# A change to a kernel

A Trainium2 kernel in raw Bass. Each change is traced through the code before it is run; then its result is given, and at the end why.

## The inputs

From the reference program:

~~~python
kernel_name = 'mk_xattn_ffn_d4_seqx_r8_9a5f14'
~~~

The reference program's inputs, by name, type and shape:

~~~text
x: float32 [32, 64, 256]
ctx_2048: float32 [32, 64, 256]
L0_xattn_gamma: float32 []
L0_ffn_gate_w: float32 [704, 256]
L0_ffn_up_w: float32 [704, 256]
L0_ffn_down_w: float32 [256, 704]
L0_ffn_gate_s: float32 [704]
L0_ffn_up_s: float32 [704]
L0_ffn_down_s: float32 [256]
L1_xattn_Wq: float32 [256, 256]
L1_xattn_bq: float32 [256]
L1_xattn_Wkv: float32 [256, 512]
L1_xattn_bkv: float32 [512]
L1_xattn_Wp: float32 [256, 256]
L1_xattn_bp: float32 [256]
L1_ffn_wq: float32 [256, 2048]
L1_ffn_bq: float32 [2048]
L1_ffn_wk: float32 [256, 2048]
L1_ffn_bk: float32 [2048]
L1_ffn_wv: float32 [256, 2048]
L1_ffn_bv: float32 [2048]
L1_ffn_wo: float32 [2048, 256]
L1_ffn_bo: float32 [256]
L1_ffn_ln1_w: float32 [256]
L1_ffn_ln1_b: float32 [256]
L1_ffn_ln2_w: float32 [256]
L1_ffn_ln2_b: float32 [256]
L1_ffn_w_gate: float32 [256, 4]
L1_ffn_we1: float32 [4, 256, 256]
L1_ffn_be1: float32 [4, 256]
L1_ffn_we2: float32 [4, 256, 256]
L1_ffn_be2: float32 [4, 256]
L2_xattn_w_in: float32 [192, 64]
L2_xattn_b_in: float32 [192]
L2_xattn_w_out: float32 [64, 64]
L2_xattn_b_out: float32 [64]
L2_xattn_w_ct: float32 [64, 64]
L2_xattn_b_ct: float32 [64]
L2_ffn_w1: float32 [1024, 256]
L2_ffn_g1: float32 [256]
L2_ffn_w2: float32 [1024, 256]
L2_ffn_g2: float32 [256]
L2_ffn_w3: float32 [256, 1024]
L2_ffn_g3: float32 [1024]
L3_ffn_gate_w: float32 [8, 256]
L3_ffn_w_gate: float32 [8, 256, 176]
L3_ffn_w_up: float32 [8, 256, 176]
L3_ffn_w_down: float32 [8, 176, 256]
L3_ffn_sw_gate: float32 [256, 352]
L3_ffn_sw_up: float32 [256, 352]
L3_ffn_sw_down: float32 [352, 256]
~~~

## The kernel

This version passes the check below. Parts that the changes do not touch are left out, as marked.

~~~python
from contextlib import ExitStack
import concourse.bass as bass
from concourse import mybir
F32 = mybir.dt.float32
BF16 = mybir.dt.bfloat16
I16 = mybir.dt.int16
ALU = mybir.AluOpType
ACT = mybir.ActivationFunctionType
AX = mybir.AxisListType
P = 128
NB, S, D = 32, 64, 256
N_TOK = NB * S
NT = N_TOK // P
DC = D // P
BANK = 512
NBLK = N_TOK // BANK
TPB = BANK // P
EPS_LN = 1e-5
ROUND = 12582912.0
LN255 = 5.541263545158426
class Program:
    ENGINES = ("tensor", "vector", "scalar", "gpsimd", "sync")
    def __init__(self, nc, ctx):
# ... lines 24 to 27 left out
        self.done = {e: ctx.enter_context(nc.semaphore(f"done_{e}")) for e in self.ENGINES[:4]}
        self.count = {}
        self.dma_sems = {}
    def _wait(self, engine, waits):
        stack = list(waits)
        while stack:
# ... lines 34 to 40 left out
            if self.waited[engine].get(name, 0) < value:
                self.waited[engine][name] = value
                self.queue[engine].append(lambda e, s=sem, v=value: e.wait_ge(s, v))
    def run(self, engine, emit, *waits, signal=True):
        self._wait(engine, waits)
# ... lines 46 to 49 left out
        sem = self.done[engine]
        self.count[name] = self.count.get(name, 0) + 1
        self.queue[engine].append(lambda e: emit(e).then_inc(sem, 1))
        return (name, sem, self.count[name])
    def pe(self, emit, *waits, signal=False):
        return self.run("tensor", emit, *waits, signal=signal)
    def dve(self, emit, *waits):
        return self.run("vector", emit, *waits)
    def act(self, emit, *waits):
        return self.run("scalar", emit, *waits)
    def pool(self, emit, *waits):
        return self.run("gpsimd", emit, self.here("gpsimd"), *waits)
    def dma(self, name, out, in_, *waits, queue="sync"):
        if name not in self.dma_sems:
            self.dma_sems[name] = self.ctx.enter_context(self.nc.semaphore(f"dma_{name}"))
        sem = self.dma_sems[name]
        self._wait(queue, waits)
        self.count[name] = self.count.get(name, 0) + 16
        self.queue[queue].append(lambda e: e.dma_start(out, in_).then_inc(sem, 16))
        return (name, sem, self.count[name])
    def here(self, engine):
        name = f"done_{engine}"
        return (name, self.done[engine], self.count[name]) if self.count.get(name) else None
    def everything(self):
        tokens = [(f"done_{e}", s, self.count[f"done_{e}"]) for e, s in self.done.items()
                  if self.count.get(f"done_{e}")]
        return tokens + [(n, s, self.count[n]) for n, s in self.dma_sems.items()]
    def barrier(self):
        for engine in self.ENGINES:
            self._wait(engine, self.everything())
# ... lines 80 to 90 left out
class Ring:
    def __init__(self, views):
        self.slots = [[v, []] for v in views]
        self.n = 0
    def take(self):
        slot = self.slots[self.n % len(self.slots)]
        self.n += 1
        free, slot[1] = slot[1], []
        return slot, free
def build(nc, A, out, upto=8, start=0):
    outer = ExitStack()
    with outer:
        p = Program(nc, outer)
        def sbuf(ctx, name, shape, dt=F32):
            return ctx.enter_context(nc.sbuf_tensor(name, shape, dt))[:]
        psum = outer.enter_context(nc.psum_tensor("psum", [P, 8 * BANK], F32))[:]
        def bank(i, n=1):
            return psum[:, i * BANK:(i + n) * BANK]
        x = sbuf(outer, "x_res", [P, NT, D])
        ctx_nat = sbuf(outer, "ctx_nat", [P, NT, D])
        ident = sbuf(outer, "ident", [P, P])
        ident_b = sbuf(outer, "ident_b", [P, P], BF16)
        ones = sbuf(outer, "ones", [P, P])
        stats = sbuf(outer, "ln_stats", [P, NT, 6])
# ... lines 115 to 140 stand in the diff
            evac_turn[0] += 1
            if evac_turn[0] % 2:
                return p.act(lambda e: e.copy(dst, src), *waits)
            return p.dve(lambda e: e.tensor_copy(dst, src), *waits)
        def transpose_all(src, src_ready, dst, ring, n_chunks=DC, idt=None, cast=None, affine=None):
            idt = ident if idt is None else idt
            done = []
            for b in range(NBLK):
                toks = []
                for c in range(n_chunks):
                    slot, free = ring.take()
                    view = slot[0][:, 0:BANK] if cast is None else slot[0].bitcast(BF16)[:, 0:BANK]
                    for i in range(TPB):
                        t = b * TPB + i
                        last = p.pe(lambda e, t=t, c=c, i=i, view=view: e.transpose(
                            view[:, i * P:(i + 1) * P], src[:, t, c * P:(c + 1) * P], idt),
                            free, src_ready[t], ident_ready, signal=(i == TPB - 1))
                    read = view if cast is None else slot[0].bitcast(cast)[:, 0:BANK]
                    to = dst[:, c, b * BANK:(b + 1) * BANK]
                    if affine is None:
                        ev = evacuate(to, read, last)
                    else:
                        w_col, b_col, col_in = affine
                        ev = p.act(lambda e, to=to, read=read, c=c: e.activation(
                            to, read, ACT.Identity, scale=w_col[:, c:c + 1], bias=b_col[:, c:c + 1]),
                            last, col_in)
                    slot[1] = [ev]
                    toks.append(ev)
                done.append(toks)
            return done
        def split3(src, parts, tmp, *waits):
            a = p.dve(lambda e: e.tensor_copy(parts[0], src), p.here("vector"), *waits)
            a = p.dve(lambda e: e.tensor_tensor(tmp, src, parts[0], ALU.subtract), a)
# ... lines 174 to 218 stand in the diff
                        st = p.dma(f"parts_out{i}{side}", parts_dram[side, t].rearrange("a p d -> p a d"),
                                   parts[i][side], ready[side])
# ... lines 221 to 233 stand in the diff
                        m = p.pe(lambda e, o=o, h=h: e.matmul(
                            o, q_stack[0:MAX_ROW, j, h * P:(h + 1) * P], k_stack[0:MAX_ROW, j, :],
                            start=True, stop=band is None), free, state[t]["loads"],
                            signal=(band is None and h == 1))
                        if band is not None:
                            m = p.pe(lambda e, o=o, h=h: e.matmul(
                                o, ident_b, band[:, h, :], start=False, stop=True),
                                signal=(h == 1))
                    mx = p.dve(lambda e: e.tensor_reduce(
                        nmax[i][:, 2 * j:2 * j + 2], slot[0].rearrange("p (h l) -> p h l", h=2),
                        AX.X, ALU.max, negate=True), m, nmax_free[i])
                    slot[1] = [mx]
                    state[t]["mx"] = mx
# ... lines 247 to 254 stand in the diff
                        m = p.pe(lambda e, a=a: e.transpose(v[:, a * P:(a + 1) * P], np_[:, a, :], ident_b),
                                 free, s, signal=(a == 2))
                    ev = p.dve(lambda e: e.tensor_copy(nt_.rearrange("r a q -> r (a q)"), v), m, nmax_free[i])
                    slot[1] = [ev]
# ... lines 259 to 336 stand in the diff
            for i in range(4):
                last = p.dve(lambda e, i=i: e.tensor_copy(
                    vtm[:, :, :, i, i * HD8:(i + 1) * HD8], v[:, :, :, i, :]), *waits)
            return last
        def layer_0():
# ... lines 342 to 386 stand in the diff
            row = sbuf(ctx_, name, [P, n])
            return row, p.dma(name, row, vec.partition_broadcast(P))
        def loaded(ctx_, name, shape, view):
            buf = sbuf(ctx_, name, shape)
            return buf, p.dma(name, buf, view)
        def wide_ffn(tag, n_rows, ups, down_w, w_in, yT, yT_ready, hidden, finish, routing=None):
            n_tiles = -(-n_rows // P)
            rows = [min(P, n_rows - P * i) for i in range(n_tiles)]
            with ExitStack() as c:
                hT = [sbuf(c, f"{tag}_hT{i}", [P, n_tiles, BANK]) for i in range(2)]
                up_ring = Ring([bank(i) for i in range(6)])
                out_ring = Ring([bank(6), bank(7)])
                h_free = [[], []]
                state = {}
                def up(b):
                    toks = []
                    for i in range(n_tiles):
                        got = []
                        for w in ups:
                            slot, free = up_ring.take()
                            for ch in range(DC):
                                last = p.pe(lambda e, ch=ch, s=slot, w=w, i=i: e.matmul(
                                    s[0][0:rows[i], :], w[:, ch, i * P:i * P + rows[i]],
# ... lines 410 to 412 left out
                            got.append((slot, last))
                        if routing is not None:
                            selector, combT, comb_ready = routing
                            slot, free = up_ring.take()
                            last = p.pe(lambda e, s=slot, i=i: e.matmul(
                                s[0][0:rows[i], :], selector[:, i * P:i * P + rows[i]],
                                combT[:, b * BANK:(b + 1) * BANK], start=True, stop=True),
                                free, comb_ready, signal=True)
                            got.append((slot, last))
                        toks.append(hidden(b, i, rows[i], got, hT[b % 2], h_free[b % 2]))
                    state[b] = toks
                def down(b):
                    for i in range(TPB):
                        t = b * TPB + i
                        slot, free = out_ring.take()
                        for k in range(n_tiles):
                            last = p.pe(lambda e, k=k, i=i, s=slot: e.matmul(
                                s[0][:, 0:D], hT[b % 2][0:rows[k], k, i * P:(i + 1) * P],
                                down_w[0:rows[k], k, :], start=(k == 0), stop=(k == n_tiles - 1)),
                                free, state[b][k], w_in, signal=(k == n_tiles - 1))
                        x_ready[t] = finish(t, slot, last)
# ... lines 434 to 439 left out
            p.barrier()
        def norm_transposed(c, tag, src, src_ready, affine=None):
            yT = sbuf(c, f"{tag}_yT", [P, DC, N_TOK])
            with ExitStack() as c2:
                y = sbuf(c2, f"{tag}_y", [P, NT, D])
                y_ready = layernorm(src, src_ready, y)
                ready = transpose_all(y, y_ready, yT, Ring([bank(i) for i in range(8)]), affine=affine)
                p.barrier()
            return yT, ready
        def route(c, tag, logits, E, softmax_again, *waits):
            pr = sbuf(c, f"{tag}_pr", [P, NT, E])
# ... lines 451 to 455 left out
            a = p.dve(lambda e: e.tensor_reduce(one, logits, AX.X, ALU.max), *waits)
# ... lines 457 to 485 left out
        def routing_stack(c, tag, comb, comb_ready, E, n_rows, selector_dram, always=0):
# ... lines 487 to 489 left out
            with ExitStack() as c2:
                sel32, s_in = loaded(c2, f"{tag}_sel32", [K, n_rows], selector_dram)
                split = sbuf(c2, f"{tag}_split", [P, NT, 3, PART_ROWS], BF16)
                tmp = sbuf(c2, f"{tag}_ctmp", [P, NT, E])
# ... lines 494 to 498 left out
                ring = Ring([bank(0), bank(1)])
                for b in range(NT // 8):
# ... lines 501 to 507 left out
                    done = p.dve(lambda e, b=b, vb=vb: e.tensor_copy(
                        combT[:, b * 8 * P:(b + 1) * 8 * P], vb[0:K, :]), m)
                    slot[1] = [done]
                p.barrier()
            return selector, combT, [done, s_done]
        INTER = A["l1_gate_wT"].shape[1]
        def layer_1():
            with ExitStack() as c:
# ... lines 516 to 525 left out
                def l1_hidden(b, i, r, got, hT, h_free):
                    gate, up_ = got
                    sl, free = silu_buf.take()
                    a = p.act(lambda e: e.activation(sl[0][0:r], gate[0][0][0:r, :], ACT.Silu,
                                                     scale=sc[0:r, 0, i:i + 1]), gate[1], free, s_in)
# ... lines 531 to 549 left out
        NH, HD = 16, 16
        HALF = N_TOK // 2
        def layer_2():
            with ExitStack() as c:
# ... lines 554 to 562 left out
                with ExitStack() as c2:
                    y = sbuf(c2, "l2_y", [P, NT, D])
                    y_ready = layernorm(x, x_ready, y)
# ... lines 566 to 573 left out
                    bv_in = p.dma("l2_bv", bv_col, A["w_l2_bv"])
                    ring = Ring([bank(i) for i in range(8)])
# ... lines 576 to 581 left out
                    for ch in range(DC):
                        evs = []
                        for b in range(NBLK):
# ... lines 585 to 590 left out
                            ev = p.act(lambda e, ch=ch, b=b, s=slot: e.activation(
                                vT[:, ch, b * BANK:(b + 1) * BANK], s[0], ACT.Identity,
                                bias=bv_col[:, ch:ch + 1]), m, bv_in)
# ... lines 594 to 684 left out
                p.barrier()
# ... lines 686 to 796 left out
                p.barrier()
# ... lines 798 to 827 left out
            p.barrier()
# ... lines 829 to 836 left out
        def layer_3_attention(h3, h3_ready):
            H3, HD3, HALF3 = 16, 128, 64
            with ExitStack() as c:
# ... lines 840 to 851 left out
                bv_row, bv_in = broadcast_row(c, "l3_bv", A["L1_ffn_bv"], H3 * HD3)
# ... lines 853 to 883 left out
                def project(b, h):
                    got = {}
                    for s_, bias in (("q", bq), ("k", bk)):
# ... lines 887 to 893 left out
                        bc, bfree = by_cos.take()
                        out_, ofree = rot[s_].take()
                        for lo in (0, HALF3):
                            hi = HALF3 - lo
                            a1 = p.act(lambda e, lo=lo, hi=hi, s=slot, sw=sw, bias=bias: e.activation(
                                sw[0][hi:hi + HALF3], s[0][lo:lo + HALF3], ACT.Identity,
                                bias=bias[lo:lo + HALF3, h:h + 1]), m, sfree, cols_in)
# ... lines 901 to 941 left out
                def attend3(n):
# ... lines 943 to 950 left out
                    pt, pfree = pT.take()
                    ev = p.act(lambda e: e.copy(pt[0], slot[0]), m, pfree)
                    slot[1] = [ev]
                    v_, v_toks = st3[n]["v"]
                    slot2, free2 = att_ring.take()
                    for i in range(TPB):
                        m = p.pe(lambda e, i=i: e.matmul(
                            slot2[0][:, i * P:(i + 1) * P], v_[0][:, i, (h % 4) * HD3:(h % 4 + 1) * HD3],
                            pt[0][:, i * P:(i + 1) * P], start=True, stop=True),
                            free2, ev, v_toks, signal=(i == TPB - 1))
# ... lines 961 to 963 left out
                    ev = p.act(lambda e: e.copy(o_[0], slot2[0]), m, ofree)
# ... lines 965 to 1003 left out
            p.barrier()
        def layer_3_mixture(h3, h3_ready):
            with ExitStack() as c:
# ... lines 1007 to 1011 left out
                cols, cols_in = loaded(c, "l3_cols_b", list(A["w_l3_cols"].shape), A["w_l3_cols"])
                be1 = cols[:, 40:48]
                be2_row, be2_in = broadcast_row(c, "l3_be2", A["w_l3_be2"], E3 * D)
                yT, yT_ready = norm_transposed(c, "l3b", h3, h3_ready, affine=(cols[:, 4:6], cols[:, 6:8], cols_in))
                logits = bank(0)[:, 0:NT * E3].rearrange("p (t e) -> p t e", e=E3)
# ... lines 1017 to 1024 left out
                def l3_hidden(b, i, r, got, hT, h_free):
                    up_, weight = got
                    sl, free = act_buf.take()
                    a = p.act(lambda e: e.activation(sl[0], up_[0][0], ACT.Gelu, bias=be1[:, i:i + 1]),
                              up_[1], free, cols_in)
# ... lines 1030 to 1035 left out
                def l3_finish(t, slot, last):
                    a = p.pool(lambda e: e.tensor_tensor(x[:, t, :], x[:, t, :], h3[:, t, :], ALU.add),
                               h3_ready[t])
                    a = p.dve(lambda e: e.tensor_tensor(x[:, t, :], x[:, t, :], slot[0][:, 0:D], ALU.add), a, last)
                    slot[1] = [a]
                    for e_ in range(E3):
                        a = p.dve(lambda e, e_=e_: e.scalar_tensor_tensor(
                            x[:, t, :], be2_row[:, e_ * D:(e_ + 1) * D], comb[:, t, e_:e_ + 1], x[:, t, :],
                            ALU.mult, ALU.add), a, be2_in)
                    return a
                wide_ffn("l3", E3 * I3, [we1], we2, [w1_in, w2_in], yT, yT_ready, l3_hidden, l3_finish, routing)
        if start <= 3 < upto:
            layer_3()
        def layer_4():
            with ExitStack() as c:
                y = sbuf(c, "l4_y", [P, NT, D])
                bd, bd_in = loaded(c, "l4_bd", [P, 5, P], A["w_l4_bd"])
                cols, cols_in = loaded(c, "l4_cols", [P, 4], A["w_l4_cols"])
                bv_row, bv_in = broadcast_row(c, "l4_bv", A["w_l4_bv"], P)
# ... lines 1055 to 1078 stand in the diff
                            s[0][:, h * P:(h + 1) * P], y[:, t, h * P:(h + 1) * P], bd[:, 2, :],
                            start=True, stop=True), sfree, signal=(h == 1))
                    v = slot[0][:, 0:D].rearrange("p (c g i d) -> p c g i d", c=2, g=4, i=4)
                    r = bv_row.rearrange("p (g i d) -> p g i d", g=4, i=4)
# ... lines 1083 to 1111 stand in the diff
            H5 = A["w_l5_w1T"].shape[1]
            HC = H5 // P
            with ExitStack() as c:
                wq5 = [sbuf(c, f"l5_wq{i}", [P, DC, H5] if i < 2 else [P, HC, D], BF16) for i in range(3)]
                consts5 = sbuf(c, "l5_consts", [P, 3, 6])
                g_row = [broadcast_row(c, f"l5_g{i + 1}", A[f"L2_ffn_g{i + 1}"], D if i < 2 else H5)
                         for i in range(3)]
                ring = Ring([bank(i) for i in range(8)])
                with ExitStack() as c2:
                    for i in range(3):
# ... lines 1122 to 1125 left out
                        a = p.dve(lambda e, k=k, f=flat: e.tensor_reduce(
                            k[:, 0:1], f, AX.X, ALU.add, apply_absolute_value=True), w_in)
                        slot, free = ring.take()
# ... lines 1129 to 1133 left out
                        a1 = p.dve(lambda e, k=k: e.tensor_scalar(k[:, 2:3], k[:, 1:2], 1e-8, None, ALU.add), a)
                        a1 = p.dve(lambda e, k=k: e.reciprocal(k[:, 2:3], k[:, 2:3]), a1)
                        a2 = p.dve(lambda e, k=k: e.tensor_scalar(k[:, 3:4], k[:, 1:2], -1.0, 1.0,
                                                                  ALU.mult, ALU.add), a)
                        a2 = p.dve(lambda e, k=k: e.reciprocal(k[:, 3:4], k[:, 3:4]), a2)
                        a2 = p.dve(lambda e, k=k: e.tensor_scalar(k[:, 4:5], k[:, 1:2], 1.0, None, ALU.add), a2)
                        a2 = p.dve(lambda e, k=k: e.tensor_tensor(k[:, 4:5], k[:, 4:5], k[:, 3:4], ALU.mult), a2)
                        t_ = p.act(lambda e, f=flat, k=k: e.activation(f, f, ACT.Tanh, scale=k[:, 2:3]), a1)
                        l_ = p.act(lambda e, k=k: e.activation(k[:, 5:6], k[:, 4:5], ACT.Ln), a2)
                        p.dve(lambda e, k=k: e.tensor_scalar(k[:, 5:6], k[:, 5:6], 0.5, None, ALU.mult), l_)
                        a = p.dve(lambda e, f=flat: e.tensor_scalar(f, f, ROUND, -ROUND, ALU.add, ALU.add), t_)
                        w_ready = p.dve(lambda e, i=i, f=flat: e.tensor_copy(
                            wq5[i].rearrange("p c h -> p (c h)"), f), a)
                    p.barrier()
# ... lines 1148 to 1153 left out
                with ExitStack() as c2:
# ... lines 1155 to 1157 left out
                    y_ready = layernorm(x, x_ready, y)
                    for t in range(NT):
                        a = p.act(lambda e, t=t: e.activation(z[0][:, t, :], y[:, t, :], ACT.Square,
                                                              accum_out=ss[:, t:t + 1]), y_ready[t])
# ... lines 1162 to 1184 left out
                    p.barrier()
# ... lines 1186 to 1210 left out
                p.barrier()
# ... lines 1212 to 1218 left out
                for t in range(NT):
# ... lines 1220 to 1241 left out
                    ev = p.act(lambda e, s=slot, hq=hq: e.copy(
# ... lines 1243 to 1245 left out
                    for k in range(HC):
                        m = p.pe(lambda e, k=k, s=slot, hq=hq: e.matmul(
                            s[0][:, 0:D], hq[0][:, k, :], wq5[2][:, k, :], start=(k == 0), stop=(k == HC - 1)),
                            free, ev, signal=(k == HC - 1))
# ... lines 1250 to 1254 left out
            p.barrier()
        if start <= 5 < upto:
            layer_5()
        def layer_6():
            with ExitStack() as c:
                y = sbuf(c, "l6_y", [P, NT, D])
                y_ready = layernorm(x, x_ready, y)
                vT6 = Ring([sbuf(c, f"l6_vT{i}", [P, DC, P]) for i in range(2)])
                score6 = Ring([sbuf(c, f"l6_score{i}", [P, DC, D]) for i in range(3)])
                ring = Ring([bank(i) for i in range(6)])
                o_ring = Ring([bank(6), bank(7)])
                for t in range(NT):
                    slot, free = ring.take()
                    for ch in range(DC):
                        m = p.pe(lambda e, t=t, ch=ch, s=slot: e.transpose(
                            s[0][:, ch * P:(ch + 1) * P], ctx_nat[:, t, ch * P:(ch + 1) * P], ident),
                            free, ctx_in, ident_in, signal=(ch == 1))
# ... lines 1272 to 1299 left out
            p.barrier()
# ... lines 1301 to 1343 left out
        def store_all():
            for t in range(NT):
                out_sem.append(p.dma("out", out.rearrange("b s d -> (b s) d")[t * P:(t + 1) * P, :],
# ... lines 1347 to 1364 left out
    ch = np.arange(D)
    band = np.where(np.abs(ch[:, None] - ch[None, :]) <= 64, 0.0, -3e38).astype(np.float32)
    band = np.ascontiguousarray(band.reshape(2, P, D).transpose(1, 0, 2))
# ... lines 1368 to 1389 left out
    cols = [columns(a.pop("L1_ffn_" + n)) for n in ("ln1_w", "ln1_b", "ln2_w", "ln2_b", "bq", "bk")]
# ... lines 1391 to 1404 left out
    cols = [b_in[0:S], b_in[S:2 * S], a.pop("L2_xattn_b_out"), a.pop("L2_xattn_b_ct")]
# ... lines 1406 to 1429 left out
~~~

## The check

Each version is built for the chip and then run in the instruction-level simulator with its race detector on. The run must end, and the outputs must be finite and agree with the reference within bounds. A version can fail by a data race, a semaphore race, a deadlock, NaN or inf, wrong values, a read of memory that it has not written, or a refusal by the build. The simulator fills memory that was never written with NaN and refuses most reads of bytes that still belong to an earlier tile.

## Change 1, to the kernel above

~~~diff
--- before.py
+++ after.py
@@ -115,26 +115,42 @@
         moments = sbuf(outer, "ln_moments", [P, NT, 2])
         std = sbuf(outer, "ln_std", [P, NT])
         rstd = sbuf(outer, "ln_rstd", [P, NT])
-        x_in = p.dma("x_in", x, A["x"].rearrange("b s d -> (b s) d").rearrange("(t p) d -> p t d", p=P))
-        ctx_in = p.dma("ctx_in", ctx_nat,
-                       A["ctx_2048"].rearrange("b s d -> (b s) d").rearrange("(t p) d -> p t d", p=P))
+        LOAD = 4
+        x_ready, ctx_ready = [], []
+        for name, dst, ready in (("x", x, x_ready), ("ctx_2048", ctx_nat, ctx_ready)):
+            rows = A[name].rearrange("b s d -> (b s) d").rearrange("(t p) d -> p t d", p=P)
+            for g in range(0, NT, LOAD):
+                ready += [p.dma(f"{name}_in{g}", dst[:, g:g + LOAD], rows[:, g:g + LOAD])] * LOAD
+        ctx_in = list(ctx_ready)
         ident_in = p.dma("ident_in", ident, A["c_ident"])
         ident_ready = p.dve(lambda e: e.tensor_copy(ident_b, ident), ident_in)
         ones_ready = p.pool(lambda e: e.memset(ones, 1.0))
-        x_ready = [x_in] * NT
-        def layernorm(src, src_ready, dst):
-            for t in range(NT):
-                s = p.dve(lambda e, t=t: e.bn_stats(stats[:, t, :], src[:, t, :]), src_ready[t])
-            for t in range(NT):
-                m = p.dve(lambda e, t=t: e.bn_aggr(moments[:, t, :], stats[:, t, :]), s)
-            v = p.dve(lambda e: e.tensor_scalar(std, moments[:, :, 1], EPS_LN, None, ALU.add), m)
-            v = p.act(lambda e: e.activation(std, std, ACT.Sqrt), v)
-            v = p.dve(lambda e: e.reciprocal(rstd, std), v)
+        def layernorm(src, src_ready, dst, gain=1.0):
+            GROUP = 4
             done = []
-            for t in range(NT):
-                done.append(p.dve(lambda e, t=t: e.tensor_scalar(
-                    dst[:, t, :], src[:, t, :], moments[:, t, 0:1], rstd[:, t:t + 1],
-                    ALU.subtract, ALU.mult), v))
+            pending = None
+            for g in range(0, NT + GROUP, GROUP):
+                if g < NT:
+                    for t in range(g, g + GROUP):
+                        s = p.dve(lambda e, t=t: e.bn_stats(stats[:, t, :], src[:, t, :]), src_ready[t])
+                    for t in range(g, g + GROUP):
+                        m = p.dve(lambda e, t=t: e.bn_aggr(moments[:, t, :], stats[:, t, :]), s)
+                    v = p.dve(lambda e, g=g: e.tensor_scalar(
+                        std[:, g:g + GROUP], moments[:, g:g + GROUP, 1], EPS_LN, None, ALU.add), m)
+                    v = p.act(lambda e, g=g: e.activation(
+                        std[:, g:g + GROUP], std[:, g:g + GROUP], ACT.Sqrt), v)
+                    new = (g, v)
+                if pending is not None:
+                    h, v = pending
+                    v = p.dve(lambda e, h=h: e.reciprocal(rstd[:, h:h + GROUP], std[:, h:h + GROUP]), v)
+                    if gain != 1.0:
+                        v = p.dve(lambda e, h=h: e.tensor_scalar(
+                            rstd[:, h:h + GROUP], rstd[:, h:h + GROUP], gain, None, ALU.mult), v)
+                    for t in range(h, h + GROUP):
+                        done.append(p.dve(lambda e, t=t: e.tensor_scalar(
+                            dst[:, t, :], src[:, t, :], moments[:, t, 0:1], rstd[:, t:t + 1],
+                            ALU.subtract, ALU.mult), v))
+                pending = new
             return done
         evac_turn = [0]
         def evacuate(dst, src, *waits):
@@ -174,45 +190,54 @@
             a = p.dve(lambda e: e.tensor_copy(parts[1], tmp), a)
             a = p.dve(lambda e: e.tensor_tensor(tmp, tmp, parts[1], ALU.subtract), a)
             return p.dve(lambda e: e.tensor_copy(parts[2], tmp), a)
+        def split3_pool(src, parts, tmp, *waits):
+            p.pool(lambda e: e.tensor_copy(parts[0], src), *waits)
+            p.pool(lambda e: e.tensor_tensor(tmp, src, parts[0], ALU.subtract))
+            p.pool(lambda e: e.tensor_copy(parts[1], tmp))
+            return p.pool(lambda e: e.tensor_tensor(parts[2], tmp, parts[1], ALU.subtract))
         HD8 = 8
         NH8 = P // HD8
         Q_PART = [0, 0, 1, 0, 1, 2]
         K_PART = [0, 1, 0, 2, 1, 0]
         MAX_ROW = 96
-        def small_head_attention(tag, make_qk, vt_ready, vt_masked, band, finish):
+        N_STACK = 4
+        CLOSE_DELAY = 3
+        def small_head_attention(tag, prepare, make_qk, vt_ready, vt_masked, vt_free, band, finish):
             with ExitStack() as c:
                 stacks = [[sbuf(c, f"{tag}_q_stack{i}", [P, NH8, D], BF16),
-                           sbuf(c, f"{tag}_k_stack{i}", [P, NH8, D], BF16)] for i in range(3)]
+                           sbuf(c, f"{tag}_k_stack{i}", [P, NH8, D], BF16)] for i in range(N_STACK)]
                 parts = [[sbuf(c, f"{tag}_parts{i}{s}", [P, 3, D], BF16) for s in "qk"] for i in range(2)]
                 tmp = sbuf(c, f"{tag}_split_tmp", [P, D])
+                max_tmp = sbuf(c, f"{tag}_max_tmp", [P, 2 * NH8])
                 nmax = [sbuf(c, f"{tag}_nmax{i}", [P, 2 * NH8]) for i in range(2)]
                 nmax_p = [sbuf(c, f"{tag}_nmaxp{i}", [P, 3, 2 * NH8], BF16) for i in range(2)]
                 nmax_t = [sbuf(c, f"{tag}_nmaxt{i}", [2 * NH8, 3, P], BF16) for i in range(2)]
-                probs = Ring([sbuf(c, f"{tag}_probs{i}", [P, 2, 2 * D]) for i in range(4)])
+                probs = Ring([sbuf(c, f"{tag}_probs{i}", [P, 2, 2 * D]) for i in range(6)])
                 ones_m = sbuf(c, f"{tag}_ones_m", [P, 4, 4 * HD8])
-                recip = sbuf(c, f"{tag}_recip", [P, D])
+                recip = Ring([sbuf(c, f"{tag}_recip{i}", [P, D]) for i in range(2)])
                 parts_dram = nc.dram_tensor(f"{tag}_parts_dram", [2, NT, 3, P, D], BF16).ap()
                 max_dram = nc.dram_tensor(f"{tag}_max_dram", [NT, 3, NH8 * D], BF16).ap()
                 zeroed = []
                 for q_stack, k_stack in stacks:
-                    p.pool(lambda e, q=q_stack: e.memset(q, 0.0))
-                    z = p.pool(lambda e, k=k_stack: e.memset(k, 0.0))
-                    zeroed.append(p.pool(lambda e, k=k_stack: e.memset(k[MAX_ROW:P], 1.0), z))
+                    zq = p.pool(lambda e, q=q_stack: e.memset(q, 0.0))
+                    zk = p.dve(lambda e, k=k_stack: e.memset(k, 0.0))
+                    zeroed.append([zq, p.dve(lambda e, k=k_stack: e.memset(k[MAX_ROW:P], 1.0), zk)])
                 z = p.pool(lambda e: e.memset(ones_m, 0.0))
                 for i in range(4):
                     ones_m_ready = p.pool(lambda e, i=i: e.memset(
                         ones_m[:, i, i * HD8:(i + 1) * HD8], 1.0), z)
-                score_ring = Ring([bank(0), bank(1)])
-                st_ring = Ring([bank(2, 2), bank(4, 2)])
+                prepare()
+                score_ring = Ring([bank(0), bank(1), bank(2)])
+                st_ring = Ring([bank(3), bank(4), bank(5)])
                 out_ring = Ring([bank(6), bank(7)])
                 order = [g * 4 + i for i in range(4) for g in range(4)]
-                stack_free = [[], [], []]
+                stack_free = [[] for _ in range(N_STACK)]
                 parts_free = [[], []]
                 nmax_free = [[], []]
                 state = {}
                 def load(t):
                     i = t % 2
-                    ready = make_qk(t, parts[i], tmp, parts_free[i], score_ring)
+                    ready = yield from make_qk(t, parts[i], tmp, parts_free[i], score_ring)
                     loads = []
                     parts_free[i] = []
                     for side in range(2):
@@ -221,13 +246,15 @@
                         parts_free[i].append(st)
                         for r, part in enumerate((Q_PART, K_PART)[side]):
                             src = parts_dram[side, t, part].rearrange("(j i) d -> i j d", i=HD8)
-                            ld = p.dma(f"stack_in{t % 3}{side}", stacks[t % 3][side][HD8 * r:HD8 * (r + 1)],
-                                       src, st, zeroed[t % 3], stack_free[t % 3])
+                            ld = p.dma(f"stack_in{t % N_STACK}{side}",
+                                       stacks[t % N_STACK][side][HD8 * r:HD8 * (r + 1)],
+                                       src, st, zeroed[t % N_STACK], stack_free[t % N_STACK])
                         loads.append(ld)
-                    state[t] = {"loads": loads}
+                    state[t]["loads"] = loads
+                    yield
                 def scores(t, j):
                     i = t % 2
-                    q_stack, k_stack = stacks[t % 3]
+                    q_stack, k_stack = stacks[t % N_STACK]
                     slot, free = score_ring.take()
                     for h in range(2):
                         o = slot[0][:, h * D:(h + 1) * D]
@@ -247,8 +274,9 @@
                 def maxima(t):
                     i = t % 2
                     np_, nt_ = nmax_p[i], nmax_t[i]
-                    s = split3(nmax[i], [np_[:, a, :] for a in range(3)], tmp[:, 0:2 * NH8],
+                    s = split3(nmax[i], [np_[:, a, :] for a in range(3)], max_tmp,
                                state[t]["mx"], nmax_free[i])
+                    yield
                     slot, free = score_ring.take()
                     v = slot[0].bitcast(BF16)[0:2 * NH8, 0:3 * P]
                     for a in range(3):
@@ -259,78 +287,95 @@
                     o = p.dma(f"max_out{i}", max_dram[t].rearrange("a (r q) -> r a q", q=P), nt_, ev)
                     nmax_free[i] = [o]
                     state[t]["max_in"] = p.dma(
-                        f"max_in{t % 3}", stacks[t % 3][0][MAX_ROW:MAX_ROW + 3].rearrange("a j d -> a (j d)"),
-                        max_dram[t], o, stack_free[t % 3])
+                        f"max_in{t % N_STACK}",
+                        stacks[t % N_STACK][0][MAX_ROW:MAX_ROW + 3].rearrange("a j d -> a (j d)"),
+                        max_dram[t], o, stack_free[t % N_STACK])
+                    yield
                 def pair(t, n):
                     i = t % 2
-                    q_stack, k_stack = stacks[t % 3]
-                    slot, free = st_ring.take()
+                    q_stack, k_stack = stacks[t % N_STACK]
+                    pr, pfree = probs.take()
                     for a in range(2):
+                        slot, free = st_ring.take()
                         j = order[2 * n + a]
                         for h in range(2):
-                            o = slot[0][:, (2 * a + h) * D:(2 * a + h + 1) * D]
+                            o = slot[0][:, h * D:(h + 1) * D]
                             m = p.pe(lambda e, o=o, h=h, j=j: e.matmul(
                                 o, k_stack[0:MAX_ROW + 3, j, h * P:(h + 1) * P],
                                 q_stack[0:MAX_ROW + 3, j, :], start=True, stop=band is None),
-                                free, state[t]["max_in"], signal=(band is None and a == 1 and h == 1))
+                                free, state[t]["max_in"], signal=(band is None and h == 1))
                             if band is not None:
                                 m = p.pe(lambda e, o=o, h=h: e.matmul(
                                     o, ident_b, band[:, h, :], start=False, stop=True),
-                                    signal=(a == 1 and h == 1))
-                    pr, pfree = probs.take()
-                    ex = p.act(lambda e: e.activation(pr[0].rearrange("p a n -> p (a n)"), slot[0], ACT.Exp),
-                               m, pfree)
-                    slot[1] = [ex]
+                                    signal=(h == 1))
+                        ex = p.act(lambda e, a=a, s=slot: e.activation(pr[0][:, a, :], s[0], ACT.Exp), m, pfree)
+                        slot[1] = [ex]
                     state[t].setdefault("pairs", []).append((pr, ex))
                     state[t]["st_done"] = m
-                def values(t, quad):
-                    if quad == 0:
+                def values(t, quad, h):
+                    if quad == 0 and h == 0:
                         state[t]["out"] = out_ring.take()
                     slot, free = state[t]["out"]
                     (pr0, ex0), (pr1, ex1) = state[t]["pairs"][2 * quad:2 * quad + 2]
                     vt = vt_masked(t)
-                    for h in range(2):
-                        for what in range(2):
-                            for g in range(4):
-                                pr = (pr0, pr1)[g // 2][0]
-                                lhs = vt[:, h, g, quad, :] if what == 0 else ones_m[:, quad, :]
-                                first = quad == 0 and h == 0 and what == 0
-                                m = p.pe(lambda e, g=g, pr=pr, lhs=lhs, what=what, h=h, first=first: e.matmul(
-                                    slot[0][32 * g:32 * g + 32, what * D:(what + 1) * D], lhs,
-                                    pr[:, g % 2, h * D:(h + 1) * D], start=first,
-                                    stop=(quad == 3 and h == 1), skip_group_check=True,
-                                    tile_position=(0, 32 * g)),
-                                    free, ex0, ex1, vt_ready(t), ones_m_ready,
-                                    signal=(h == 1 and what == 1 and g == 3))
-                    pr0[1] = [m]
-                    pr1[1] = [m]
-                    state[t]["pv"] = m
-                recip_free = []
+                    for what in range(2):
+                        for g in range(4):
+                            pr = (pr0, pr1)[g // 2][0]
+                            lhs = vt[:, h, g, quad, :] if what == 0 else ones_m[:, quad, :]
+                            first = quad == 0 and h == 0 and what == 0
+                            m = p.pe(lambda e, g=g, pr=pr, lhs=lhs, what=what, first=first: e.matmul(
+                                slot[0][32 * g:32 * g + 32, what * D:(what + 1) * D], lhs,
+                                pr[:, g % 2, h * D:(h + 1) * D], start=first,
+                                stop=(quad == 3 and h == 1), skip_group_check=True,
+                                tile_position=(0, 32 * g)),
+                                free, ex0, ex1, state[t]["vt"], ones_m_ready,
+                                signal=(h == 1 and what == 1 and g == 3))
+                    if h == 1:
+                        pr0[1] = [m]
+                        pr1[1] = [m]
+                        state[t]["pv"] = m
+                        vt_free[t] = m
                 def close(t):
+                    for _ in range(CLOSE_DELAY):
+                        yield
                     slot = state[t]["out"][0]
-                    r = p.dve(lambda e: e.reciprocal(recip, slot[0][:, D:2 * D]), state[t]["pv"], p.here("vector"),
-                              list(recip_free))
-                    a = p.dve(lambda e: e.tensor_tensor(recip, slot[0][:, 0:D], recip, ALU.mult), r)
+                    recip_, rfree = recip.take()
+                    r = p.dve(lambda e: e.reciprocal(recip_[0], slot[0][:, D:2 * D]), state[t]["pv"], rfree)
+                    yield
+                    a = p.dve(lambda e: e.tensor_tensor(recip_[0], slot[0][:, 0:D], recip_[0], ALU.mult), r)
                     slot[1] = [a]
-                    recip_free[:] = [finish(t, recip, a, score_ring)]
-                load(0)
-                for t in range(NT + 1):
-                    if t + 1 < NT:
-                        load(t + 1)
-                    for n in range(NH8 // 2):
+                    yield
+                    yield from finish(t, recip_, a, score_ring)
+                per_tile = NH8 // 2
+                lead = per_tile + per_tile // 2
+                lag = per_tile + per_tile // 2
+                background = []
+                for g in range(-lead, NT * per_tile + lag + 2 * per_tile):
+                    t, n = divmod(g + lead, per_tile)
+                    if n == 0 and t < NT:
+                        state[t] = {}
+                        background.append(load(t))
+                    t, n = divmod(g, per_tile)
+                    if 0 <= t < NT:
+                        scores(t, 2 * n)
+                        scores(t, 2 * n + 1)
+                        if n == per_tile - 1:
+                            background.append(maxima(t))
+                    if g - lag >= 0:
+                        t, n = divmod(g - lag - 3, per_tile)
+                        if 0 <= t < NT:
+                            values(t, n // 2, n % 2)
+                            if n == per_tile - 1:
+                                background.append(close(t))
+                        t, n = divmod(g - lag, per_tile)
                         if t < NT:
-                            scores(t, 2 * n)
-                            scores(t, 2 * n + 1)
-                        if t >= 1:
-                            pair(t - 1, n)
-                            if n % 2 == 1 and n >= 3:
-                                values(t - 1, n // 2 - 1)
-                    if t >= 1:
-                        values(t - 1, 3)
-                        stack_free[(t - 1) % 3] = [state[t - 1]["st_done"]]
-                        close(t - 1)
-                    if t < NT:
-                        maxima(t)
+                            pair(t, n)
+                            if n == 0:
+                                state[t]["vt"] = vt_ready(t)
+                            if n == per_tile - 1:
+                                stack_free[t % N_STACK] = [state[t]["st_done"]]
+                    background = [task for task in background if next(task, "ended") != "ended"]
+                assert not background
             p.barrier()
         def masked_values(vtm, src_bank, *waits):
             v = src_bank.rearrange("p (c g i d) -> p c g i d", c=2, g=4, i=4)
@@ -342,45 +387,32 @@
             with ExitStack() as c:
                 gamma = sbuf(c, "gamma", [P, 1])
                 gamma_in = p.dma("gamma_in", gamma, A["L0_xattn_gamma"].partition_broadcast(P))
-                vtm = [sbuf(c, f"l0_vtm{i}", [P, 2, 4, 4, 32]) for i in range(2)]
+                N_VT = 5
+                vtm = [sbuf(c, f"l0_vtm{i}", [P, 2, 4, 4, 32]) for i in range(N_VT)]
                 vtm_zero = [p.pool(lambda e, v=v: e.memset(v, 0.0)) for v in vtm]
                 y = sbuf(c, "l0_y", [P, NT, D])
-                y_ready = layernorm(x, x_ready, y)
-                vt_state = {}
+                y_ready, vt_ready, vt_free = [], {}, {}
                 def l0_qk(t, parts, tmp, free, ring):
-                    q = p.dve(lambda e: e.tensor_scalar(y[:, t, :], y[:, t, :], HD8 ** -0.5, None, ALU.mult),
-                              y_ready[t])
-                    q = split3(y[:, t, :], [parts[0][:, a, :] for a in range(3)], tmp, q, free)
-                    k = split3(ctx_nat[:, t, :], [parts[1][:, a, :] for a in range(3)], tmp, q, ctx_in, free)
+                    q = split3_pool(y[:, t, :], [parts[0][:, a, :] for a in range(3)], tmp, y_ready[t], free)
+                    k = split3_pool(ctx_nat[:, t, :], [parts[1][:, a, :] for a in range(3)], tmp, ctx_ready[t])
+                    slot, free = ring.take()
+                    for ch in range(DC):
+                        m = p.pe(lambda e, ch=ch: e.transpose(
+                            slot[0][:, ch * P:(ch + 1) * P], ctx_nat[:, t, ch * P:(ch + 1) * P], ident),
+                            free, ctx_ready[t], ident_in, signal=(ch == 1))
+                    slot[1] = [masked_values(vtm[t % N_VT], slot[0][:, 0:D], m, vtm_zero[t % N_VT],
+                                             vt_free.get(t - N_VT))]
+                    vt_ready[t] = slot[1][0]
+                    yield
                     return [q, k]
-                vt_ctx = sbuf(c, "l0_vt_all", [P, NT, D])
-                tr_ring = Ring([bank(i) for i in range(8)])
-                for t in range(NT):
-                    slot, free = tr_ring.take()
-                    for ch in range(DC):
-                        m = p.pe(lambda e, t=t, ch=ch, s=slot: e.transpose(
-                            s[0][:, ch * P:(ch + 1) * P], ctx_nat[:, t, ch * P:(ch + 1) * P], ident),
-                            free, ctx_in, ident_in, signal=(ch == 1))
-                    ev = evacuate(vt_ctx[:, t, :], slot[0][:, 0:D], m)
-                    slot[1] = [ev]
-                    vt_state[t] = ev
-                vt_made = {}
-                def l0_vt(t):
-                    return vtm[t % 2]
-                def l0_vt_ready(t):
-                    if t not in vt_made:
-                        vt_made[t] = masked_values(vtm[t % 2], vt_ctx[:, t, :], vt_state[t], vtm_zero[t % 2],
-                                                   l0_free[t % 2])
-                    return vt_made[t]
-                l0_free = [[], []]
-                p.barrier()
                 def l0_finish(t, att, ready, ring):
-                    l0_free[t % 2] = [ready]
                     done = p.dve(lambda e: e.scalar_tensor_tensor(
-                        x[:, t, :], att, gamma[:, 0:1], x[:, t, :], ALU.mult, ALU.add), ready, gamma_in)
+                        x[:, t, :], att[0], gamma[:, 0:1], x[:, t, :], ALU.mult, ALU.add), ready, gamma_in)
+                    att[1] = [done]
                     x_ready[t] = done
-                    return done
-                small_head_attention("l0", l0_qk, l0_vt_ready, l0_vt, None, l0_finish)
+                    yield
+                small_head_attention("l0", lambda: y_ready.extend(layernorm(x, x_ready, y, gain=HD8 ** -0.5)),
+                                     l0_qk, lambda t: vt_ready[t], lambda t: vtm[t % N_VT], vt_free, None, l0_finish)
         if start <= 0 < upto:
             layer_0()
         def broadcast_row(ctx_, name, vec, n):
@@ -1055,24 +1087,31 @@
                 band32, band_in = loaded(c, "l4_band32", [P, 2, D], A["c_band"])
                 band = sbuf(c, "l4_band", [P, 2, D], BF16)
                 band_ready = p.act(lambda e: e.copy(band, band32), band_in)
-                vtm = [sbuf(c, f"l4_vtm{i}", [P, 2, 4, 4, 32]) for i in range(3)]
+                N_VT = 5
+                vtm = [sbuf(c, f"l4_vtm{i}", [P, 2, 4, 4, 32]) for i in range(N_VT)]
                 vtm_zero = [p.pool(lambda e, v=v: e.memset(v, 0.0)) for v in vtm]
-                qk = sbuf(c, "l4_qk", [P, D])
-                gated = sbuf(c, "l4_gated", [P, D])
-                y_ready = layernorm(x, x_ready, y)
-                vt_tok, vt_free = {}, {}
+                qk = Ring([sbuf(c, f"l4_qk{i}", [P, D]) for i in range(2)])
+                gated = Ring([sbuf(c, f"l4_gated{i}", [P, D]) for i in range(2)])
+                q_bias = sbuf(c, "l4_q_bias", [P, 1])
+                q_bias_ready = p.dve(lambda e: e.tensor_scalar(
+                    q_bias, cols[:, 0:1], HD8 ** -0.5, None, ALU.mult), cols_in)
+                y_ready, vt_tok, vt_free = [], {}, {}
                 def l4_qk(t, parts, tmp, free, ring):
                     ready = []
-                    for s_ in range(2):
+                    for s_, (scale, bias) in enumerate(((HD8 ** -0.5, q_bias), (1.0, cols[:, 1:2]))):
                         slot, sfree = ring.take()
                         m = p.pe(lambda e, s=slot, s_=s_: e.matmul(
                             s[0][:, 0:D], bd[:, s_, :], y[:, t, :], start=True, stop=True),
                             sfree, y_ready[t], bd_in, band_ready, signal=True)
-                        a = p.dve(lambda e, s=slot, s_=s_: e.tensor_scalar(
-                            qk, s[0][:, 0:D], cols[:, s_:s_ + 1], HD8 ** -0.5 if s_ == 0 else 1.0,
-                            ALU.add, ALU.mult), m, cols_in, p.here("vector"))
+                        buf, bfree = qk.take()
+                        a = p.act(lambda e, s=slot, b=buf, scale=scale, bias=bias: e.activation(
+                            b[0], s[0][:, 0:D], ACT.Identity, scale=scale, bias=bias),
+                            m, cols_in, q_bias_ready, bfree)
                         slot[1] = [a]
-                        ready.append(split3(qk, [parts[s_][:, k, :] for k in range(3)], tmp, a, free))
+                        a = split3_pool(buf[0], [parts[s_][:, k, :] for k in range(3)], tmp, a, free)
+                        buf[1] = [a]
+                        ready.append(a)
+                        yield
                     slot, sfree = ring.take()
                     for h in range(2):
                         m = p.pe(lambda e, s=slot, h=h: e.matmul(
@@ -1083,29 +1122,35 @@
                     for i in range(4):
                         for h in range(2):
                             a = p.dve(lambda e, i=i, h=h: e.tensor_tensor(
-                                vtm[t % 3][:, h, :, i, i * HD8:(i + 1) * HD8], v[:, h, :, i, :], r[:, :, i, :],
-                                ALU.add), m, bv_in, vtm_zero[t % 3], vt_free.get(t - 3))
+                                vtm[t % N_VT][:, h, :, i, i * HD8:(i + 1) * HD8], v[:, h, :, i, :], r[:, :, i, :],
+                                ALU.add), m, bv_in, vtm_zero[t % N_VT], vt_free.get(t - N_VT))
                     slot[1] = [a]
                     vt_tok[t] = a
+                    yield
                     return ready
                 def l4_finish(t, att, ready, ring):
-                    vt_free[t] = ready
                     slot, free = ring.take()
-                    m = p.pe(lambda e, s=slot: e.matmul(s[0][:, 0:D], bd[:, 3, :], att, start=True, stop=True),
+                    m = p.pe(lambda e: e.matmul(slot[0][:, 0:D], bd[:, 3, :], att[0], start=True, stop=True),
                              free, ready, signal=True)
-                    a = p.act(lambda e, s=slot: e.activation(gated, s[0][:, 0:D], ACT.Relu, bias=cols[:, 2:3]),
-                              m, p.here("tensor"))
+                    att[1] = [m]
+                    g_, gfree = gated.take()
+                    a = p.act(lambda e: e.activation(g_[0], slot[0][:, 0:D], ACT.Relu, bias=cols[:, 2:3]),
+                              m, gfree)
                     slot[1] = [a]
-                    a = p.dve(lambda e: e.tensor_tensor(gated, gated, ctx_nat[:, t, :], ALU.mult), a)
-                    slot, free = ring.take()
-                    m2 = p.pe(lambda e, s=slot: e.matmul(s[0][:, 0:D], bd[:, 4, :], gated, start=True, stop=True),
-                              free, a, signal=True)
-                    a = p.dve(lambda e, s=slot: e.scalar_tensor_tensor(
-                        x[:, t, :], s[0][:, 0:D], cols[:, 3:4], x[:, t, :], ALU.add, ALU.add), m2)
-                    slot[1] = [a]
+                    yield
+                    a = p.dve(lambda e: e.tensor_tensor(g_[0], g_[0], ctx_nat[:, t, :], ALU.mult), a)
+                    yield
+                    slot2, free2 = ring.take()
+                    m2 = p.pe(lambda e: e.matmul(slot2[0][:, 0:D], bd[:, 4, :], g_[0], start=True, stop=True),
+                              free2, a, signal=True)
+                    g_[1] = [m2]
+                    a = p.dve(lambda e: e.scalar_tensor_tensor(
+                        x[:, t, :], slot2[0][:, 0:D], cols[:, 3:4], x[:, t, :], ALU.add, ALU.add), m2)
+                    slot2[1] = [a]
                     x_ready[t] = a
-                    return m
-                small_head_attention("l4", l4_qk, lambda t: vt_tok[t], lambda t: vtm[t % 3], band, l4_finish)
+                    yield
+                small_head_attention("l4", lambda: y_ready.extend(layernorm(x, x_ready, y)), l4_qk,
+                                     lambda t: vt_tok[t], lambda t: vtm[t % N_VT], vt_free, band, l4_finish)
         if start <= 4 < upto:
             layer_4()
         def layer_5():
~~~

### Trace

1. Hunks in order.
- Loads: `x_in` and `ctx_in` become four DMAs each over `dst[:, g:g+4]`, semaphores `x_in0..12` and `ctx_2048_in0..12`. `ctx_in` becomes a list.
- `layernorm`: groups of 4, normalising one group late, with a `gain`.
- `split3_pool`: three-way split on GpSimd, last part written directly.
- `small_head_attention`: 4 stacks, `max_tmp`, 6 `probs`, 2 `recip`, k memsets on Vector, score banks 0-2, st banks 3-5, out banks 6-7, generators stepped once per `g`.
- `maxima`, `pair`, `values`, `close`: split in segments; `stack_free`, `vt_free` move.
- Layer 0: `vtm` x5, transpose and masking inside `l0_qk`, one barrier removed.
- Layer 4: `vtm` x5, `qk` and `gated` rings, `q_bias`, scaling on ScalarE.

2. Loads. `ready += [...] * LOAD` extends the list in place, so each of `x_ready` and `ctx_ready` has 16 tokens. Each DMA has its own semaphore with one wait value of 16. Nested lists already reach `_wait` in the old code (`stack_free[t % 3]`, `state[t]["loads"]`), so a list in `ctx_in` is accepted. Uses of the old name `x_in` in unprinted lines cannot be seen.

3. `layernorm`, first trip g=0: stats 0-3, aggr waits `s`, std[0:4] waits `m`, Sqrt on ScalarE, `new=(0,v)`. g=4: stats for 4-7, then h=0: reciprocal waits the ScalarE token, gain waits it, normalise waits gain. Last trip g=16: only h=12 runs. `done` gets 16 tokens in order. Could `bn_aggr` read unfinished stats? `s` is the last count of an in-order engine, so it covers all four. The slices of std and rstd are disjoint between groups. (x-mean)*(rstd*gain) equals the old product up to rounding.

4. SBUF in layer 0: x 16, ctx 16, y 16, stacks 4x16=64, parts 6, tmp 1, probs 24, recip 2, vtm 20 KiB, and under 3 KiB of small ones: about 168 KiB. Layer 4 adds about 10 KiB (bd 2.5, band32 2, band 1, qk 2, gated 2, row 0.5). The Trainium skill puts the usable space near 208 KiB, so both fit. PSUM uses 3+3+2 = 8 banks.

5. Schedule: per_tile=8, lead=12, lag=12. `load(t)` starts at g=8t-12, scores at 8t..8t+7, maxima at 8t+7 and 8t+8, pairs at 8t+12..8t+19, values at 8t+15..8t+22, close appended at 8t+22. All queued waits name tokens already created, so emission order is a topological order and no cycle can form. What remains is whether a free list is read before it is filled.

6. Stacks: `stack_free[t % 4]` is set at 8t+19; `load(t+4)` first runs at 8t+20. Closed by at least one step. `stack_in{t%4}` gets six increments of 16; the wait is on all 96, and the next batch waits on `st_done`, behind PE's waits on `loads` and `max_in`. In layer 4 loads are issued at 8t-9, before scores at 8t. `max_in` is set at 8t+8, before 8t+12, and writes rows 96-98 while scores read 0-95.

7. k memset: the Vector 0.0 write precedes the 1.0 write, which waits `zk`; `zeroed` holds both engines' tokens and every `ld` waits them. Partition 96 with 32 rows is an ordinary quadrant. Layer 4's memsets follow a barrier on all engines.

8. `parts`: `load(t+2)` reads `parts_free[i]` at 8t+4, filled by 8t-9. In `l0_qk` the k split carries no `free`; does it overwrite parts[1] under the store? The q split waited `free`, holding both sides' stores, earlier on the same queue. Closed. `tmp` is now GpSimd only, and `p.pool` always waits `here("gpsimd")`, which covers the warning about Q7 cores not ordering one another. `max_tmp` is Vector only, behind `here("vector")`. All GpSimd operands are SBUF.

9. `probs`, 6 slots: pair 2q is taken at 12+2q, released at `values(q,1)` at 16+2q, retaken at 18+2q. Pair 2q+1 is retaken at 19+2q. Values for quad q need pair 2q+1, emitted at 13+2q, and run from 15+2q. `ex` is the second Exp only, but ScalarE is strict FIFO, so its count covers a=0 also.

10. `st_ring` and `score_ring`: every take has its `slot[1]=` before the next yield, in `scores`, `maxima`, `l0_qk`, `l4_qk` (three takes), and `l4_finish` (two takes). No second taker can see an empty list. PE writes a bank only after its last reader, so no collision arises.

11. `out_ring`: taken at 8t+15, slot[1] filled in `close` at 8t+26 (delays at 22, 23, 24; reciprocal at 25; multiply at 26), retaken by t+2 at 8t+31. `start=first` clears each quadrant once; columns D:2D then overwrite as their bits are clear. Splitting by h adds no other writer to that bank.

12. `vtm`: `vt_free[t]` set at 8t+22; t+5 masks at 8t+28 (layer 0) or 8t+30 (layer 4). `state[t]["vt"]` is set at 8t+12, before values at 8t+15. For t<5 `.get` gives None, already tolerated in the old layer 4.

13. Removed waits. `here("vector")` before the reciprocal: replaced by `rfree`, the layer-0 update or layer-4 matmul reading that buffer; `att[1]` is filled by 8t+27, retake at 8t+41. `here("tensor")` before gated: `gfree` is m2, filled at 8t+29, next reuse at 8t+43. The removed layer-0 barrier guarded banks 0-7 of a deleted transpose ring. Vector's ctx_nat read in layer 4 is covered by earlier barriers on every DMA semaphore. `ident_b` is read by PE after waiting `s`, a Vector token later than its copy.

14. Late closures: queued lambdas run later. `pair` rebinds `slot` but passes `s=slot` and `o=o`; `values` has h as an argument; `l4_qk` binds `s`, `b`, `scale`, `bias`; `l4_finish` uses `slot` and `slot2` separately. `split3_pool` captures its own parameters.

15. Arithmetic in layer 4: s*x + s*b with `q_bias` = s*b equals (x+b)*s; ScalarE waits `q_bias_ready`. The direct third part rounds to bf16 once, as before.

16. End: g runs to 155; close(15) starts at 142 and ends by 150, so `assert not background` holds.

17. No fault was found. The riskiest access is the load into stack t%4, where `load(t+4)` first runs one step after its release; `stack_free[t % N_STACK] = [state[t]["st_done"]]` at g=8t+19 closes it. Residual risk lies in unprinted lines. The forecast is a pass.

Verdict before the run: it passes the check (chance of passing: 88 in 100).

### Result

The version passed the check.

## Why change 1 passed

A near version failed with a data race:

~~~text
RaceCondition: Single-core race (core 0)
WRITE(l0_vtm0) without proper synchronization with prior op READ(l0_vtm0) which is PE instruction #189, but this WRITE is only synchronized with PE instructions through #184.
Prior Instruction I-316 :  PE Matmult wait:S[done_scalar]>=20 out=[dt.float32@psum_set+3072:[[4096, 32], [1, 256]]] in=[dt.float32@l0_probs0_set:[[1024, 128], [1, 256]], dt.float32@l0_vtm0_set+96:[[1024, 128], [1, 32]]] start_tensor_calc=False stop_tensor_calc=False tile_size=(128, 32) tile_position=(0, 0) 
[cut]
~~~

From that version to this one:

~~~diff
--- before.py
+++ after.py
@@ -203,5 +203,5 @@
         N_STACK = 4
         CLOSE_DELAY = 3
-        def small_head_attention(tag, prepare, make_qk, vt_ready, vt_masked, band, finish):
+        def small_head_attention(tag, prepare, make_qk, vt_ready, vt_masked, vt_free, band, finish):
             with ExitStack() as c:
                 stacks = [[sbuf(c, f"{tag}_q_stack{i}", [P, NH8, D], BF16),
@@ -335,4 +335,5 @@
                         pr1[1] = [m]
                         state[t]["pv"] = m
+                        vt_free[t] = m
                 def close(t):
                     for _ in range(CLOSE_DELAY):
@@ -387,5 +388,5 @@
                 gamma = sbuf(c, "gamma", [P, 1])
                 gamma_in = p.dma("gamma_in", gamma, A["L0_xattn_gamma"].partition_broadcast(P))
-                N_VT = 4
+                N_VT = 5
                 vtm = [sbuf(c, f"l0_vtm{i}", [P, 2, 4, 4, 32]) for i in range(N_VT)]
                 vtm_zero = [p.pool(lambda e, v=v: e.memset(v, 0.0)) for v in vtm]
@@ -406,5 +407,4 @@
                     return [q, k]
                 def l0_finish(t, att, ready, ring):
-                    vt_free[t] = ready
                     done = p.dve(lambda e: e.scalar_tensor_tensor(
                         x[:, t, :], att[0], gamma[:, 0:1], x[:, t, :], ALU.mult, ALU.add), ready, gamma_in)
@@ -413,5 +413,5 @@
                     yield
                 small_head_attention("l0", lambda: y_ready.extend(layernorm(x, x_ready, y, gain=HD8 ** -0.5)),
-                                     l0_qk, lambda t: vt_ready[t], lambda t: vtm[t % N_VT], None, l0_finish)
+                                     l0_qk, lambda t: vt_ready[t], lambda t: vtm[t % N_VT], vt_free, None, l0_finish)
         if start <= 0 < upto:
             layer_0()
@@ -1088,5 +1088,5 @@
                 band = sbuf(c, "l4_band", [P, 2, D], BF16)
                 band_ready = p.act(lambda e: e.copy(band, band32), band_in)
-                N_VT = 4
+                N_VT = 5
                 vtm = [sbuf(c, f"l4_vtm{i}", [P, 2, 4, 4, 32]) for i in range(N_VT)]
                 vtm_zero = [p.pool(lambda e, v=v: e.memset(v, 0.0)) for v in vtm]
@@ -1130,5 +1130,4 @@
                     return ready
                 def l4_finish(t, att, ready, ring):
-                    vt_free[t] = ready
                     slot, free = ring.take()
                     m = p.pe(lambda e: e.matmul(slot[0][:, 0:D], bd[:, 3, :], att[0], start=True, stop=True),
@@ -1152,5 +1151,5 @@
                     yield
                 small_head_attention("l4", lambda: y_ready.extend(layernorm(x, x_ready, y)), l4_qk,
-                                     lambda t: vt_tok[t], lambda t: vtm[t % N_VT], band, l4_finish)
+                                     lambda t: vt_tok[t], lambda t: vtm[t % N_VT], vt_free, band, l4_finish)
         if start <= 4 < upto:
             layer_4()
~~~

The easiest place to break was reuse of the masked-value buffers, because a release token helps only if it is stored before the reusing load asks for it. `values` for tile t is issued at g=8t+15..8t+22.

In the near version `N_VT = 4`, and `vt_free[t] = ready` ran in the finish generator at 8t+27. `load(t+4)` masks at 8t+20 in layer 0, so `vt_free.get(t - N_VT)` gave None.

The message fits tile 0. `psum_set+3072` is bank 6, `l0_vtm0_set+96` is h=0, g=0, quad 3, and `done_scalar>=20` is 4 Sqrts plus 16 Exps. PE instructions through g=20 number 84+10+6+36+48 = 184, the last being load(4)'s transpose, on which the masking write waits. Four score matmuls follow, then #189, the first of `values(0, 3, 0)`.

Now `vt_free[t] = m` is stored at 8t+22 and `load(t+5)` masks at 8t+28 (8t+30 in layer 4), so the wait exists. In layer 0 the moved token alone would not suffice with four buffers: 8t+20 precedes 8t+22 (not run). The rule, a reader's token must exist before the overwrite is queued, comes from the code and the message.

On a chip. No chip run of this version is shown, and a pass in the simulator leaves that open.

The trace in hindsight. The forecast was right. Step 12 decided it: "`vt_free[t]` set at 8t+22; t+5 masks at 8t+28 (layer 0) or 8t+30 (layer 4)", which recounts exactly. One detail of step 4 is false: the small tiles of layer 0 come to about 4.3 KiB, not under 3 (`nmax_t` alone takes 1.5 KiB), so the total is near 170 KiB, which still fits. Steps 6, 9, 11 and 13 recount too: 8t+19 against 8t+20 for the stacks, 18+2q against 16+2q for probs, 8t+31 against 8t+26 for the out bank, 8t+41 against 8t+27 for recip. Step 10 leaves the take in `pair` unlisted, though `pair` has no yield and fills `slot[1]` before its next take. Step 2's doubt about unprinted uses of `x_in`, and step 17's about unprinted lines, are settled for the simulator by the pass.

To carry over. When a change makes a kernel prefetch further ahead and keeps release tokens in Python lists or dicts, compare the trip at which each token is stored with the trip at which the next user of that buffer looks it up; `.get` returning None silently drops the wait.
